# A change to a kernel

A Trainium2 kernel in Tile for eight cores. Each change is traced through the code before it is run; then its result is given, and at the end why.

## The inputs

From the reference program:

~~~python
kernel_name = 'mk_seq_postln_d1_jaxref_r4_d1227e'
~~~

The reference program's inputs, by name, type and shape, before any split over the cores:

~~~text
L0_attn_x: bfloat16 [4, 512, 512]
L0_attn_Wq: bfloat16 [512, 2048]
L0_attn_Wk: bfloat16 [512, 2048]
L0_attn_Wv: bfloat16 [512, 2048]
L0_attn_Wproj: bfloat16 [2048, 512]
L0_attn_q_rms_w: bfloat16 [128]
L0_attn_k_rms_w: bfloat16 [128]
L0_attn_subln_w: bfloat16 [128]
L0_ffn_w_router: bfloat16 [512, 8]
L0_ffn_w_fc: bfloat16 [8, 512, 512]
L0_ffn_w_proj: bfloat16 [8, 512, 512]
~~~

## The kernel

This version passes the check below.

~~~python
import math
import numpy as np
import concourse.bass as bass
from concourse import mybir
BF = mybir.dt.bfloat16
F32 = mybir.dt.float32
AF = mybir.ActivationFunctionType
ALU = mybir.AluOpType
EPS = 1e-5
D = 128
NH = 8
NE = 8
def input_shard_spec():
    return {
        "L0_attn_x": (("core_a", "core_b"), None, None),
        "L0_attn_Wq": (None, "hbm"),
        "L0_attn_Wk": (None, "hbm"),
        "L0_attn_Wv": (None, "hbm"),
        "L0_attn_Wproj": ("hbm", None),
    }
def _slope(h):
    return 2.0 ** (-0.5 * (h + 1))
def _groups(slot):
    if slot < 2:
        return [(j, j + 1, 128 * j + 64) for j in range(4)]
    if slot < 4:
        return [(0, 2, 128), (2, 4, 384)]
    return [(0, 4, 256)]
def _bias_columns():
    cols = {}
    for h in range(NH):
        for i in range(4):
            for (j0, j1, ref) in _groups(h):
                if j1 > i:
                    cols.setdefault((h, 128 * i - ref), len(cols))
    return cols
BCOLS = _bias_columns()
def _bias_table():
    p = np.arange(128, dtype=np.float64)
    t = np.zeros((8, 128, len(BCOLS)), np.float32)
    for r in range(8):
        for (h, delta), c in BCOLS.items():
            t[r, :, c] = _slope(h + 8 * (r % 2)) * (p + delta)
    return t
def _const_matrices():
    c = np.zeros((128, 4, 128), np.float32)
    c[:, 0] = np.eye(128)
    for R in range(8):
        for q in range(16):
            for j in range(2):
                c[R * 16 + q, 1 + j, j * 64 + (R // 2) * 16 + q] = 1.0
    c[:, 3] = 1.0
    return c
def kernel(tc, ins, outs):
    nc = tc.nc
    import ml_dtypes
    x, Wq, Wk, Wv, Wp = (ins["L0_attn_" + n] for n in ("x", "Wq", "Wk", "Wv", "Wproj"))
    out = outs[0]
    nc.scalar.preload_act_table_set("natural_log_exp_and_others")
    pid = nc.sync.partition_id()
    cmat_d = nc.inline_tensor(_const_matrices().astype(ml_dtypes.bfloat16), name="cmat_d")
    btab_d = nc.inline_tensor(_bias_table(), name="btab_d")
    groups = [list(range(8))]
    with (
        tc.sbuf_pool(name="const", bufs=1) as cp,
        tc.sbuf_pool(name="wts", bufs=1) as wp,
        tc.sbuf_pool(name="work", bufs=2) as sp,
        tc.sbuf_pool(name="small", bufs=4) as sm,
        tc.psum_pool(name="ps", bufs=2) as ps,
    ):
        cm = cp.tile([128, 4, 128], BF, name="cm")
        xs = cp.tile([128, 4, 512], BF, name="xs")
        wqs = wp.tile([128, 4, 1024], BF, name="wqs")
        wks = wp.tile([128, 4, 1024], BF, name="wks")
        wvs = wp.tile([128, 4, 1024], BF, name="wvs")
        wps = wp.tile([128, 8, 512], BF, name="wps")
        rw = cp.tile([128, 3], BF, name="rw")
        btab = cp.tile([128, len(BCOLS)], F32, name="btab")
        xr = x[0].rearrange("(a p) c -> p a c", p=128)
        nc.scalar.dma_start(out=cm[:], in_=cmat_d[:])
        nc.sync.dma_start(out=xs[:, 0:2], in_=xr[:, 0:2])
        nc.sync.dma_start(out=xs[:, 2:4], in_=xr[:, 2:4])
        for i, n in enumerate(("q_rms_w", "k_rms_w", "subln_w")):
            nc.scalar.dma_start(out=rw[:, i : i + 1], in_=ins["L0_attn_" + n].rearrange("(p o) -> p o", o=1))
        for hf in range(2):
            s = slice(512 * hf, 512 * hf + 512)
            for t, w in ((wqs, Wq), (wks, Wk), (wvs, Wv)):
                nc.sync.dma_start(out=t[:, :, s], in_=w.rearrange("(a p) c -> p a c", p=128)[:, :, s])
            if hf == 0:
                nc.sync.dma_start(out=btab[:], in_=btab_d[bass.ds(pid, 1)].rearrange("o p c -> (o p) c"))
        nc.sync.dma_start(out=wps[:], in_=Wp.rearrange("(h p) c -> p h c", p=128))
        wr = cp.tile([128, 4, 8], BF, name="wr")
        nc.sync.dma_start(out=wr[:], in_=ins["L0_ffn_w_router"].rearrange("(a p) e -> p a e", p=128))
        wfc, wpj = [], []
        for e in range(NE):
            f = wp.tile([128, 4, 512], BF, name=f"wfc{e}")
            nc.sync.dma_start(out=f[:], in_=ins["L0_ffn_w_fc"][e].rearrange("(a p) d -> p a d", p=128))
            g = wp.tile([128, 4, 512], BF, name=f"wpj{e}")
            nc.sync.dma_start(out=g[:], in_=ins["L0_ffn_w_proj"][e].rearrange("(a p) d -> p a d", p=128))
            wfc.append(f)
            wpj.append(g)
        ident, msel, ones = cm[:, 0], (cm[:, 1], cm[:, 2]), cm[:, 3]
        epst = cp.tile([128, 2], F32, name="epst")
        nc.vector.memset(epst[:, 0:1], EPS)
        nc.vector.memset(epst[:, 1:2], -0.5 * math.log(D))
        eps_c, lsc_c = epst[:, 0:1], epst[:, 1:2]
        wqk = cp.tile([128, 1], F32, name="wqk")
        nc.vector.tensor_mul(wqk[:], rw[:, 0:1], rw[:, 1:2])
        subw = cp.tile([128, 1], F32, name="subw")
        nc.vector.tensor_copy(subw[:], rw[:, 2:3])
        iota8 = cp.tile([128, 8], F32, name="iota8")
        nc.gpsimd.iota(iota8[:], pattern=[[1, 8]], base=0, channel_multiplier=0, allow_small_or_imprecise_dtypes=True)
        xT = cp.tile([128, 4, 512], BF, name="xT")
        for c in range(4):
            tp = ps.tile([128, 512], BF, name="tp", tag="misc")
            for a in range(4):
                nc.tensor.transpose(tp[:, a * 128 : a * 128 + 128], xs[:, a, c * 128 : c * 128 + 128], ident)
            (nc.vector.tensor_copy if c % 2 else nc.scalar.copy)(xT[:, c, :], tp[:])
        vx = cp.tile([128, 4, NH, 129], BF, name="vx")
        nc.vector.memset(vx[:, :, :, 128:129], 1.0)
        yT = [cp.tile([128, 512], BF, name=f"yT{h}") for h in range(NH)]
        state = {}
        def qk(h):
            hs = slice(h * 128, h * 128 + 128)
            qp = ps.tile([128, 512], F32, name="qp", tag="mm")
            for k in range(4):
                nc.tensor.matmul(qp[:], wqs[:, k, hs], xT[:, k, :], start=k == 0, stop=k == 3)
            q2 = sp.tile([128, 512], BF, name="q2")
            nc.scalar.activation(q2[:], qp[:], AF.Square)
            ss = ps.tile([128, 512], F32, name="ss", tag="misc")
            nc.tensor.matmul(ss[:], ones, q2[:], start=True, stop=True)
            lq = sp.tile([128, 512], F32, name="lq")
            nc.scalar.activation(lq[:], ss[:], AF.Ln, bias=eps_c, scale=1.0 / D)
            rq = sp.tile([128, 512], F32, name="rq")
            nc.scalar.activation(rq[:], lq[:], AF.Exp, scale=-0.5)
            qh = sp.tile([128, 512], BF, name="qh")
            nc.vector.scalar_tensor_tensor(qh[:], qp[:], wqk[:], rq[:], ALU.mult, ALU.mult)
            kp = ps.tile([128, 512], F32, name="kp", tag="mm")
            for k in range(4):
                nc.tensor.matmul(kp[:], wks[:, k, hs], xT[:, k, :], start=k == 0, stop=k == 3)
            k2 = sp.tile([128, 512], BF, name="k2")
            nc.scalar.activation(k2[:], kp[:], AF.Square)
            kh = sp.tile([128, 512], BF, name="kh")
            nc.vector.tensor_copy(kh[:], kp[:])
            ks = ps.tile([128, 4], F32, name="ks", tag="misc")
            for i in range(4):
                nc.tensor.matmul(ks[:, i : i + 1], k2[:, i * 128 : i * 128 + 128], ones[:, 0:1], start=True, stop=True)
            lk = sm.tile([128, 4], F32, name="lk")
            nc.scalar.activation(lk[:], ks[:], AF.Ln, bias=eps_c, scale=1.0 / D)
            rk = sm.tile([128, 4], F32, name="rk")
            nc.scalar.activation(rk[:], lk[:], AF.Exp, bias=lsc_c, scale=-0.5)
            state[h] = (qh, kh, rk)
        def vproj(g, i):
            vp = ps.tile([128, 512], F32, name="vp", tag="mm")
            for k in range(4):
                nc.tensor.matmul(vp[:], xT[:, k, i * 128 : i * 128 + 128], wvs[:, k, g * 512 : g * 512 + 512], start=k == 0, stop=k == 3)
            nc.vector.tensor_copy(vx[:, i, 4 * g : 4 * g + 4, 0:128], vp.rearrange("p (h d) -> p h d", h=4))
        def attn(h):
            qh, kh, rk = state.pop(h)
            pts = []
            for i in range(4):
                w = 512 - 128 * i
                sps = ps.tile([128, 512], F32, name="sps", tag="S")
                nc.tensor.matmul(sps[:, 0:w], kh[:, i * 128 : i * 128 + 128], qh[:, i * 128 : 512], start=True, stop=True)
                pt = sp.tile([128, w], BF, name=f"pt{i}")
                for (j0, j1, ref) in _groups(h):
                    a, b = max(j0, i), j1
                    if a >= b:
                        continue
                    col = BCOLS[(h, 128 * i - ref)]
                    sl = slice(128 * (a - i), 128 * (b - i))
                    nc.scalar.activation(pt[:, sl], sps[:, sl], AF.Exp, bias=btab[:, col : col + 1], scale=rk[:, i : i + 1])
                nc.gpsimd.affine_select(out=pt[:, 0:128], in_=pt[:, 0:128], pattern=[[1, 128]], compare_op=ALU.is_ge, fill=0.0, base=0, channel_multiplier=-1)
                pts.append(pt)
            yn = sp.tile([128, 4, 128], BF, name="yn")
            for jj in range(2):
                yp = ps.tile([128, 2, 129], F32, name="yp", tag="y")
                for o in range(2):
                    j = 2 * jj + o
                    for i in range(j + 1):
                        nc.tensor.matmul(yp[:, o, :], pts[i][:, 128 * (j - i) : 128 * (j - i) + 128], vx[:, i, h, :], start=i == 0, stop=i == j)
                rl = sm.tile([128, 2], F32, name="rl")
                nc.vector.reciprocal(rl[:], yp[:, :, 128])
                sq = sm.tile([128, 2], F32, name="sq")
                junk = sp.tile([128, 2, 128], BF, name="junk")
                for o in range(2):
                    nc.scalar.activation(junk[:, o, :], yp[:, o, 0:128], AF.Square, scale=rl[:, o : o + 1], accum_out=sq[:, o : o + 1])
                ly = sm.tile([128, 2], F32, name="ly")
                nc.scalar.activation(ly[:], sq[:], AF.Ln, bias=eps_c, scale=1.0 / D)
                ry = sm.tile([128, 2], F32, name="ry")
                nc.scalar.activation(ry[:], ly[:], AF.Exp, scale=-0.5)
                rr = sm.tile([128, 2], F32, name="rr")
                nc.vector.tensor_mul(rr[:], ry[:], rl[:])
                nc.vector.tensor_tensor(yn[:, 2 * jj : 2 * jj + 2, :], yp[:, :, 0:128], rr[:].unsqueeze(2).broadcast_to([128, 2, 128]), ALU.mult)
            tp = ps.tile([128, 512], BF, name="tp", tag="misc")
            for j in range(4):
                nc.tensor.transpose(tp[:, j * 128 : j * 128 + 128], yn[:, j, :], ident)
            nc.scalar.activation(yT[h][:], tp[:], AF.Copy, scale=subw[:])
        for h in range(NH):
            qk(h)
            if h % 4 == 0:
                for i in range(4):
                    vproj(h // 4, i)
            if h > 0:
                attn(h - 1)
        attn(NH - 1)
        x1T = cp.tile([128, 4, 256], BF, name="x1T")
        x1f, wtok = [], []
        recvs = []
        for pc in range(2):
            part = cp.tile([128, 2, 512], BF, name=f"part{pc}")
            recv = cp.tile([128, 2, 512], BF, name=f"recv{pc}")
            for o in range(2):
                a = 2 * pc + o
                pp = ps.tile([128, 512], F32, name="pp", tag="mm")
                for h in range(NH):
                    nc.tensor.matmul(pp[:], yT[h][:, a * 128 : a * 128 + 128], wps[:, h, :], start=h == 0, stop=h == NH - 1)
                nc.vector.scalar_tensor_tensor(part[:, o, :], xs[:, a, :], 0.5, pp[:], ALU.mult, ALU.add)
            with tc.collective(replica_groups=groups, shared_outs=[recv[:]], sems=1) as cc:
                inc = cc.remote_dma_broadcast_einops(recv[:], part[:], remote_sem=cc.sems[0], rearrange="R (S q) a f -> S (R q) a f")
                cc.wait_inc(cc.sems[0], inc, acquire=[recv[:]])
            recvs.append(recv)
        for pc in range(2):
            recv = recvs[pc]
            xp = ps.tile([128, 512], F32, name="xp", tag="y")
            for j in range(2):
                nc.tensor.matmul(xp[:], msel[j], recv[:, j, :], start=j == 0, stop=j == 1)
            x1 = cp.tile([128, 512], F32, name=f"x1_{pc}")
            x1b = sp.tile([128, 512], BF, name="x1b")
            layernorm(nc, sm, xp, eps_c, [(nc.vector, x1b[:]), (nc.vector, x1[:])])
            tp = ps.tile([128, 512], BF, name="tp", tag="misc")
            for c in range(4):
                nc.tensor.transpose(tp[:, c * 128 : c * 128 + 128], x1b[:, c * 128 : c * 128 + 128], ident)
            nc.scalar.copy(x1T[:, :, pc * 128 : pc * 128 + 128], tp.rearrange("p (c t) -> p c t", c=4))
            lg = ps.tile([128, 8], F32, name="lg", tag="misc")
            for k in range(4):
                nc.tensor.matmul(lg[:], x1T[:, k, pc * 128 : pc * 128 + 128], wr[:, k, :], start=k == 0, stop=k == 3)
            lgs = sm.tile([128, 8], F32, name="lgs")
            nc.vector.tensor_copy(lgs[:], lg[:])
            mx = sm.tile([128, 8], F32, name="mx")
            ix = sm.tile([128, 8], mybir.dt.uint32, name="ix")
            nc.vector.max_with_indices(mx[:], ix[:], lgs[:])
            ixf = sm.tile([128, 2], F32, name="ixf")
            nc.vector.tensor_copy(ixf[:], ix[:, 0:2])
            ed = sm.tile([128, 1], F32, name="ed")
            nc.vector.tensor_sub(ed[:], mx[:, 1:2], mx[:, 0:1])
            nc.scalar.activation(ed[:], ed[:], AF.Exp)
            p1 = sm.tile([128, 2], F32, name="p1")
            nc.vector.tensor_scalar(p1[:, 1:2], ed[:], 1.0, None, ALU.add)
            nc.vector.reciprocal(p1[:, 0:1], p1[:, 1:2])
            nc.vector.tensor_mul(p1[:, 1:2], p1[:, 0:1], ed[:])
            wa = sm.tile([128, 8], F32, name="wa")
            nc.vector.tensor_scalar(wa[:], iota8[:], ixf[:, 0:1], p1[:, 0:1], ALU.is_equal, ALU.mult)
            wb = sm.tile([128, 8], F32, name="wb")
            nc.vector.tensor_scalar(wb[:], iota8[:], ixf[:, 1:2], p1[:, 1:2], ALU.is_equal, ALU.mult)
            wt = cp.tile([128, 8], F32, name=f"wt{pc}")
            nc.vector.tensor_add(wt[:], wa[:], wb[:])
            x1f.append(x1)
            wtok.append(wt)
        for e in range(NE):
            hh = sp.tile([128, 4, 256], BF, name="hh")
            for dp in range(2):
                hp = ps.tile([128, 2, 256], F32, name="hp", tag="S")
                for dd in range(2):
                    d = 2 * dp + dd
                    for k in range(4):
                        nc.tensor.matmul(hp[:, dd, :], wfc[e][:, k, d * 128 : d * 128 + 128], x1T[:, k, :], start=k == 0, stop=k == 3)
                r = sp.tile([128, 2, 256], BF, name="r")
                nc.scalar.activation(r[:], hp[:], AF.Relu)
                nc.vector.tensor_mul(hh[:, 2 * dp : 2 * dp + 2, :], r[:], r[:])
            for tt in range(2):
                yp = ps.tile([128, 512], F32, name="ype", tag="mm")
                for k in range(4):
                    nc.tensor.matmul(yp[:], hh[:, k, tt * 128 : tt * 128 + 128], wpj[e][:, k, :], start=k == 0, stop=k == 3)
                nc.vector.scalar_tensor_tensor(x1f[tt][:], yp[:], wtok[tt][:, e : e + 1], x1f[tt][:], ALU.mult, ALU.add)
        for pc in range(2):
            ob = cp.tile([128, 512], BF, name=f"ob{pc}")
            layernorm(nc, sm, x1f[pc], eps_c, [(nc.vector, ob[:])])
            every = cp.tile([128, 8, 512], BF, name=f"every{pc}")
            with tc.collective(replica_groups=groups, shared_outs=[every[:]], sems=1) as cc:
                inc = cc.remote_dma_broadcast_einops(every[:], ob[:], remote_sem=cc.sems[0], repeat="R p f -> S p R f")
                cc.wait_inc(cc.sems[0], inc, acquire=[every[:]])
            for j in range(2):
                a = 2 * pc + j
                for b in range(4):
                    (nc.sync if b % 2 else nc.scalar).dma_start(
                        out=out[b, a * 128 : a * 128 + 128, :].rearrange("(r q) f -> q r f", q=16),
                        in_=every[j * 64 + b * 16 : j * 64 + b * 16 + 16],
                    )
def layernorm(nc, sm, src, eps_c, dsts):
    st = sm.tile([128, 6], F32, name="st")
    nc.vector.bn_stats(st[:], src[:])
    mv = sm.tile([128, 2], F32, name="mv")
    nc.vector.bn_aggr(mv[:], st[:])
    lv = sm.tile([128, 1], F32, name="lv")
    nc.scalar.activation(lv[:], mv[:, 1:2], AF.Ln, bias=eps_c)
    rv = sm.tile([128, 1], F32, name="rv")
    nc.scalar.activation(rv[:], lv[:], AF.Exp, scale=-0.5)
    for eng, dst in dsts:
        eng.tensor_scalar(dst, src[:], mv[:, 0:1], rv[:], ALU.subtract, ALU.mult)
~~~

## The check

Each version is built for the chip and then run in the instruction-level simulator with its race detector on. The run must end, and the outputs must be finite and agree with the reference within bounds. A version can fail by a data race, a semaphore race, a deadlock, NaN or inf, wrong values, a read of memory that it has not written, or a refusal by the build. The simulator fills memory that was never written with NaN and refuses most reads of bytes that still belong to an earlier tile. Tile gives a tile its slot at its first write; tiles of one tag take their slots in the order in which the code first writes them, while other ready work may be reordered; a deadlock over slots is found when the kernel is built.

## Change 1, to the kernel above

~~~diff
--- before.py
+++ after.py
@@ -4,12 +4,15 @@
 from concourse import mybir
 BF = mybir.dt.bfloat16
 F32 = mybir.dt.float32
+I32 = mybir.dt.int32
 AF = mybir.ActivationFunctionType
 ALU = mybir.AluOpType
+AX = mybir.AxisListType
 EPS = 1e-5
 D = 128
 NH = 8
 NE = 8
+SAFE_W = 34.0 / math.sqrt(D)
 def input_shard_spec():
     return {
         "L0_attn_x": (("core_a", "core_b"), None, None),
@@ -23,24 +26,30 @@
 def _groups(slot):
     if slot < 2:
         return [(j, j + 1, 128 * j + 64) for j in range(4)]
-    if slot < 4:
-        return [(0, 2, 128), (2, 4, 384)]
-    return [(0, 4, 256)]
+    return [(0, 2, 128), (2, 4, 384)]
 def _bias_columns():
     cols = {}
-    for h in range(NH):
+    for h in range(4):
         for i in range(4):
             for (j0, j1, ref) in _groups(h):
                 if j1 > i:
                     cols.setdefault((h, 128 * i - ref), len(cols))
     return cols
 BCOLS = _bias_columns()
-def _bias_table():
+NB = len(BCOLS)
+def _tables():
+    import ml_dtypes
     p = np.arange(128, dtype=np.float64)
-    t = np.zeros((8, 128, len(BCOLS)), np.float32)
+    t = np.zeros((8, 128, NB + 16 + 8), np.float32)
     for r in range(8):
         for (h, delta), c in BCOLS.items():
             t[r, :, c] = _slope(h + 8 * (r % 2)) * (p + delta)
+        for i in range(4):
+            for h in range(4, 8):
+                f = np.exp(_slope(h + 8 * (r % 2)) * (p + 128 * i - 256)).astype(np.float32)
+                t[r, :, NB + 4 * i + h - 4] = f.astype(ml_dtypes.bfloat16).astype(np.float32)
+        for h in range(8):
+            t[r, :, NB + 16 + h] = _slope(h + 8 * (r % 2))
     return t
 def _const_matrices():
     c = np.zeros((128, 4, 128), np.float32)
@@ -59,7 +68,7 @@
     nc.scalar.preload_act_table_set("natural_log_exp_and_others")
     pid = nc.sync.partition_id()
     cmat_d = nc.inline_tensor(_const_matrices().astype(ml_dtypes.bfloat16), name="cmat_d")
-    btab_d = nc.inline_tensor(_bias_table(), name="btab_d")
+    tab_d = nc.inline_tensor(_tables(), name="tab_d")
     groups = [list(range(8))]
     with (
         tc.sbuf_pool(name="const", bufs=1) as cp,
@@ -75,11 +84,13 @@
         wvs = wp.tile([128, 4, 1024], BF, name="wvs")
         wps = wp.tile([128, 8, 512], BF, name="wps")
         rw = cp.tile([128, 3], BF, name="rw")
-        btab = cp.tile([128, len(BCOLS)], F32, name="btab")
+        rwb = cp.tile([128, 2, 128], BF, name="rwb")
+        tab = cp.tile([128, NB + 24], F32, name="tab")
         xr = x[0].rearrange("(a p) c -> p a c", p=128)
+        nc.sync.dma_start(out=xs[:, 0:2], in_=xr[:, 0:2])
         nc.scalar.dma_start(out=cm[:], in_=cmat_d[:])
-        nc.sync.dma_start(out=xs[:, 0:2], in_=xr[:, 0:2])
-        nc.sync.dma_start(out=xs[:, 2:4], in_=xr[:, 2:4])
+        for i, n in enumerate(("q_rms_w", "k_rms_w")):
+            nc.scalar.dma_start(out=rwb[:, i, :], in_=ins["L0_attn_" + n].rearrange("(o p) -> o p", o=1).broadcast_to([128, 128]))
         for i, n in enumerate(("q_rms_w", "k_rms_w", "subln_w")):
             nc.scalar.dma_start(out=rw[:, i : i + 1], in_=ins["L0_attn_" + n].rearrange("(p o) -> p o", o=1))
         for hf in range(2):
@@ -87,7 +98,8 @@
             for t, w in ((wqs, Wq), (wks, Wk), (wvs, Wv)):
                 nc.sync.dma_start(out=t[:, :, s], in_=w.rearrange("(a p) c -> p a c", p=128)[:, :, s])
             if hf == 0:
-                nc.sync.dma_start(out=btab[:], in_=btab_d[bass.ds(pid, 1)].rearrange("o p c -> (o p) c"))
+                nc.sync.dma_start(out=tab[:], in_=tab_d[bass.ds(pid, 1)].rearrange("o p c -> (o p) c"))
+        nc.sync.dma_start(out=xs[:, 2:4], in_=xr[:, 2:4])
         nc.sync.dma_start(out=wps[:], in_=Wp.rearrange("(h p) c -> p h c", p=128))
         wr = cp.tile([128, 4, 8], BF, name="wr")
         nc.sync.dma_start(out=wr[:], in_=ins["L0_ffn_w_router"].rearrange("(a p) e -> p a e", p=128))
@@ -100,141 +112,163 @@
             wfc.append(f)
             wpj.append(g)
         ident, msel, ones = cm[:, 0], (cm[:, 1], cm[:, 2]), cm[:, 3]
-        epst = cp.tile([128, 2], F32, name="epst")
-        nc.vector.memset(epst[:, 0:1], EPS)
-        nc.vector.memset(epst[:, 1:2], -0.5 * math.log(D))
-        eps_c, lsc_c = epst[:, 0:1], epst[:, 1:2]
+        wab = cp.tile([128, 128], F32, name="wab")
+        nc.vector.tensor_mul(wab[:], rwb[:, 0], rwb[:, 1])
+        wmx = cp.tile([128, 2], F32, name="wmx")
+        nc.vector.tensor_reduce(wmx[:, 0:1], wab[:], AX.X, ALU.max, apply_absolute_value=True)
+        safe = cp.tile([128, 1], F32, name="safe")
+        nc.vector.tensor_scalar(safe[:], wmx[:, 0:1], SAFE_W, None, ALU.is_le)
+        unsafe = cp.tile([1, 1], I32, name="unsafe")
+        nc.vector.tensor_scalar(unsafe[:], wmx[0:1, 0:1], SAFE_W, None, ALU.is_gt)
+        wqk0 = cp.tile([128, 1], F32, name="wqk0")
+        nc.vector.scalar_tensor_tensor(wqk0[:], rw[:, 0:1], 1.0 / math.sqrt(D), rw[:, 1:2], ALU.mult, ALU.mult)
         wqk = cp.tile([128, 1], F32, name="wqk")
-        nc.vector.tensor_mul(wqk[:], rw[:, 0:1], rw[:, 1:2])
+        nc.vector.tensor_mul(wqk[:], wqk0[:], safe[:])
         subw = cp.tile([128, 1], F32, name="subw")
-        nc.vector.tensor_copy(subw[:], rw[:, 2:3])
+        nc.vector.tensor_mul(subw[:], rw[:, 2:3], safe[:])
         iota8 = cp.tile([128, 8], F32, name="iota8")
         nc.gpsimd.iota(iota8[:], pattern=[[1, 8]], base=0, channel_multiplier=0, allow_small_or_imprecise_dtypes=True)
-        xT = cp.tile([128, 4, 512], BF, name="xT")
-        for c in range(4):
-            tp = ps.tile([128, 512], BF, name="tp", tag="misc")
-            for a in range(4):
-                nc.tensor.transpose(tp[:, a * 128 : a * 128 + 128], xs[:, a, c * 128 : c * 128 + 128], ident)
-            (nc.vector.tensor_copy if c % 2 else nc.scalar.copy)(xT[:, c, :], tp[:])
+        xT = [cp.tile([128, 4, 256], BF, name=f"xT{p}") for p in range(2)]
+        def xtrans(p):
+            for cc_ in range(2):
+                tp = ps.tile([128, 2, 2, 128], BF, name="tp", tag="misc")
+                for c in range(2):
+                    for o in range(2):
+                        nc.tensor.transpose(tp[:, c, o, :], xs[:, 2 * p + o, (2 * cc_ + c) * 128 : (2 * cc_ + c) * 128 + 128], ident)
+                (nc.vector.tensor_copy if cc_ else nc.scalar.copy)(xT[p][:, 2 * cc_ : 2 * cc_ + 2, :], tp.rearrange("p c o t -> p c (o t)"))
         vx = cp.tile([128, 4, NH, 129], BF, name="vx")
-        nc.vector.memset(vx[:, :, :, 128:129], 1.0)
-        yT = [cp.tile([128, 512], BF, name=f"yT{h}") for h in range(NH)]
-        state = {}
-        def qk(h):
-            hs = slice(h * 128, h * 128 + 128)
-            qp = ps.tile([128, 512], F32, name="qp", tag="mm")
-            for k in range(4):
-                nc.tensor.matmul(qp[:], wqs[:, k, hs], xT[:, k, :], start=k == 0, stop=k == 3)
-            q2 = sp.tile([128, 512], BF, name="q2")
+        nc.gpsimd.memset(vx[:, :, 0:4, 128:129], 1.0)
+        vfac = tab[:, NB : NB + 16].rearrange("p (i h) -> p i h", i=4)
+        nc.gpsimd.tensor_copy(vx[:, :, 4:8, 128], vfac)
+        khT = [cp.tile([128, 2, 512], BF, name=f"kh{u}") for u in range(4)]
+        rkk = [cp.tile([128, 2, 4], F32, name=f"rk{u}") for u in range(4)]
+        yT = [[cp.tile([128, 2, 256], BF, name=f"yT{p}{u}") for u in range(4)] for p in range(2)]
+        qhs = {}
+        def qk(p, u):
+            ts = slice(256 * p, 256 * p + 256)
+            qp = ps.tile([128, 2, 256], F32, name="qp", tag="mm")
+            for o in range(2):
+                for k in range(4):
+                    nc.tensor.matmul(qp[:, o], wqs[:, k, (2 * u + o) * 128 : (2 * u + o) * 128 + 128], xT[p][:, k, :], start=k == 0, stop=k == 3)
+            q2 = sp.tile([128, 2, 256], BF, name="q2")
             nc.scalar.activation(q2[:], qp[:], AF.Square)
-            ss = ps.tile([128, 512], F32, name="ss", tag="misc")
+            kp = ps.tile([128, 2, 256], F32, name="kp", tag="mm")
+            for o in range(2):
+                for k in range(4):
+                    nc.tensor.matmul(kp[:, o], wks[:, k, (2 * u + o) * 128 : (2 * u + o) * 128 + 128], xT[p][:, k, :], start=k == 0, stop=k == 3)
+            ss = ps.tile([128, 2, 256], F32, name="ss", tag="misc")
             nc.tensor.matmul(ss[:], ones, q2[:], start=True, stop=True)
-            lq = sp.tile([128, 512], F32, name="lq")
-            nc.scalar.activation(lq[:], ss[:], AF.Ln, bias=eps_c, scale=1.0 / D)
-            rq = sp.tile([128, 512], F32, name="rq")
+            lq = sp.tile([128, 2, 256], F32, name="lq")
+            nc.scalar.activation(lq[:], ss[:], AF.Ln, bias=EPS, scale=1.0 / D)
+            rq = sp.tile([128, 2, 256], F32, name="rq")
             nc.scalar.activation(rq[:], lq[:], AF.Exp, scale=-0.5)
-            qh = sp.tile([128, 512], BF, name="qh")
+            nc.vector.tensor_copy(khT[u][:, :, ts], kp[:])
+            k2 = sp.tile([128, 2, 256], BF, name="k2")
+            nc.gpsimd.tensor_mul(k2[:], khT[u][:, :, ts], khT[u][:, :, ts])
+            qh = sp.tile([128, 2, 256], BF, name="qh")
             nc.vector.scalar_tensor_tensor(qh[:], qp[:], wqk[:], rq[:], ALU.mult, ALU.mult)
-            kp = ps.tile([128, 512], F32, name="kp", tag="mm")
-            for k in range(4):
-                nc.tensor.matmul(kp[:], wks[:, k, hs], xT[:, k, :], start=k == 0, stop=k == 3)
-            k2 = sp.tile([128, 512], BF, name="k2")
-            nc.scalar.activation(k2[:], kp[:], AF.Square)
-            kh = sp.tile([128, 512], BF, name="kh")
-            nc.vector.tensor_copy(kh[:], kp[:])
-            ks = ps.tile([128, 4], F32, name="ks", tag="misc")
-            for i in range(4):
-                nc.tensor.matmul(ks[:, i : i + 1], k2[:, i * 128 : i * 128 + 128], ones[:, 0:1], start=True, stop=True)
-            lk = sm.tile([128, 4], F32, name="lk")
-            nc.scalar.activation(lk[:], ks[:], AF.Ln, bias=eps_c, scale=1.0 / D)
-            rk = sm.tile([128, 4], F32, name="rk")
-            nc.scalar.activation(rk[:], lk[:], AF.Exp, bias=lsc_c, scale=-0.5)
-            state[h] = (qh, kh, rk)
-        def vproj(g, i):
-            vp = ps.tile([128, 512], F32, name="vp", tag="mm")
-            for k in range(4):
-                nc.tensor.matmul(vp[:], xT[:, k, i * 128 : i * 128 + 128], wvs[:, k, g * 512 : g * 512 + 512], start=k == 0, stop=k == 3)
-            nc.vector.tensor_copy(vx[:, i, 4 * g : 4 * g + 4, 0:128], vp.rearrange("p (h d) -> p h d", h=4))
-        def attn(h):
-            qh, kh, rk = state.pop(h)
-            pts = []
-            for i in range(4):
-                w = 512 - 128 * i
-                sps = ps.tile([128, 512], F32, name="sps", tag="S")
-                nc.tensor.matmul(sps[:, 0:w], kh[:, i * 128 : i * 128 + 128], qh[:, i * 128 : 512], start=True, stop=True)
-                pt = sp.tile([128, w], BF, name=f"pt{i}")
-                for (j0, j1, ref) in _groups(h):
-                    a, b = max(j0, i), j1
-                    if a >= b:
-                        continue
-                    col = BCOLS[(h, 128 * i - ref)]
-                    sl = slice(128 * (a - i), 128 * (b - i))
-                    nc.scalar.activation(pt[:, sl], sps[:, sl], AF.Exp, bias=btab[:, col : col + 1], scale=rk[:, i : i + 1])
-                nc.gpsimd.affine_select(out=pt[:, 0:128], in_=pt[:, 0:128], pattern=[[1, 128]], compare_op=ALU.is_ge, fill=0.0, base=0, channel_multiplier=-1)
-                pts.append(pt)
-            yn = sp.tile([128, 4, 128], BF, name="yn")
-            for jj in range(2):
+            ks = ps.tile([128, 2, 2], F32, name="ks", tag="misc")
+            for o in range(2):
+                for i in range(2):
+                    nc.tensor.matmul(ks[:, o, i : i + 1], k2[:, o, i * 128 : i * 128 + 128], ones[:, 0:1], start=True, stop=True)
+            lk = sm.tile([128, 2, 2], F32, name="lk")
+            nc.scalar.activation(lk[:], ks[:], AF.Ln, bias=EPS, scale=1.0 / D)
+            nc.scalar.activation(rkk[u][:, :, 2 * p : 2 * p + 2], lk[:], AF.Exp, scale=-0.5)
+            qhs[p, u] = qh
+        def vproj(p, g):
+            for o in range(2):
+                i = 2 * p + o
+                vp = ps.tile([128, 4, 128], F32, name="vp", tag="mm")
+                for k in range(4):
+                    nc.tensor.matmul(vp[:], xT[p][:, k, o * 128 : o * 128 + 128], wvs[:, k, g * 512 : g * 512 + 512], start=k == 0, stop=k == 3)
+                if g == 0:
+                    nc.vector.tensor_copy(vx[:, i, 0:4, 0:128], vp[:])
+                else:
+                    nc.vector.tensor_tensor(vx[:, i, 4:8, 0:128], vp[:], vfac[:, i].unsqueeze(2).broadcast_to([128, 4, 128]), ALU.mult)
+        def attn(p, u):
+            qh = qhs.pop((p, u))
+            y1 = sp.tile([128, 2, 2, 128], BF, name="y1")
+            sq = sm.tile([128, 4], F32, name="sq")
+            for o in range(2):
+                h = 2 * u + o
+                pts = []
+                for b in range(p + 1):
+                    sps = ps.tile([128, 2, 256], F32, name="sps", tag="S")
+                    pt = sp.tile([128, 2, 256], BF, name=f"pt{b}")
+                    diag = b == p
+                    for ii in range(2):
+                        i = 2 * b + ii
+                        f = ii if diag else 0
+                        n = 256 - 128 * f
+                        nc.tensor.matmul(sps[:, ii, 0:n], khT[u][:, o, i * 128 : i * 128 + 128], qh[:, o, 128 * f : 256], start=True, stop=True)
+                        rk = rkk[u][:, o, i : i + 1]
+                        if h >= 4:
+                            nc.scalar.activation(pt[:, ii, 0:n], sps[:, ii, 0:n], AF.Exp, scale=rk)
+                        else:
+                            for (j0, j1, ref) in _groups(h):
+                                a, e = max(j0, i, 2 * p), min(j1, 2 * p + 2)
+                                if a >= e:
+                                    continue
+                                col = BCOLS[(h, 128 * i - ref)]
+                                sl = slice(128 * (a - 2 * p - f), 128 * (e - 2 * p - f))
+                                nc.scalar.activation(pt[:, ii, sl], sps[:, ii, sl], AF.Exp, bias=tab[:, col : col + 1], scale=rk)
+                    if diag:
+                        nc.gpsimd.affine_select(out=pt[:, :, 0:128], in_=pt[:, :, 0:128], pattern=[[0, 2], [1, 128]], compare_op=ALU.is_ge, fill=0.0, base=0, channel_multiplier=-1)
+                    pts.append(pt)
                 yp = ps.tile([128, 2, 129], F32, name="yp", tag="y")
-                for o in range(2):
-                    j = 2 * jj + o
+                for jo in range(2):
+                    j = 2 * p + jo
                     for i in range(j + 1):
-                        nc.tensor.matmul(yp[:, o, :], pts[i][:, 128 * (j - i) : 128 * (j - i) + 128], vx[:, i, h, :], start=i == 0, stop=i == j)
+                        f = i % 2 if i // 2 == p else 0
+                        c0 = 128 * (jo - f)
+                        nc.tensor.matmul(yp[:, jo, :], pts[i // 2][:, i % 2, c0 : c0 + 128], vx[:, i, h, :], start=i == 0, stop=i == j)
                 rl = sm.tile([128, 2], F32, name="rl")
                 nc.vector.reciprocal(rl[:], yp[:, :, 128])
-                sq = sm.tile([128, 2], F32, name="sq")
-                junk = sp.tile([128, 2, 128], BF, name="junk")
-                for o in range(2):
-                    nc.scalar.activation(junk[:, o, :], yp[:, o, 0:128], AF.Square, scale=rl[:, o : o + 1], accum_out=sq[:, o : o + 1])
-                ly = sm.tile([128, 2], F32, name="ly")
-                nc.scalar.activation(ly[:], sq[:], AF.Ln, bias=eps_c, scale=1.0 / D)
-                ry = sm.tile([128, 2], F32, name="ry")
-                nc.scalar.activation(ry[:], ly[:], AF.Exp, scale=-0.5)
-                rr = sm.tile([128, 2], F32, name="rr")
-                nc.vector.tensor_mul(rr[:], ry[:], rl[:])
-                nc.vector.tensor_tensor(yn[:, 2 * jj : 2 * jj + 2, :], yp[:, :, 0:128], rr[:].unsqueeze(2).broadcast_to([128, 2, 128]), ALU.mult)
+                nc.vector.tensor_tensor(y1[:, o], yp[:, :, 0:128], rl[:].unsqueeze(2).broadcast_to([128, 2, 128]), ALU.mult)
+                for jo in range(2):
+                    junk = sp.tile([128, 128], BF, name="junk")
+                    c = 2 * o + jo
+                    nc.vector.tensor_tensor_reduce(junk[:], y1[:, o, jo], y1[:, o, jo], 1.0, 0.0, ALU.mult, ALU.add, sq[:, c : c + 1])
+            ly = sm.tile([128, 4], F32, name="ly")
+            nc.scalar.activation(ly[:], sq[:], AF.Ln, bias=EPS, scale=1.0 / D)
+            ry = sm.tile([128, 4], F32, name="ry")
+            nc.scalar.activation(ry[:], ly[:], AF.Exp, scale=-0.5)
+            yn = sp.tile([128, 4, 128], BF, name="yn")
+            nc.gpsimd.tensor_tensor(yn[:], y1.rearrange("p o j d -> p (o j) d"), ry[:].unsqueeze(2).broadcast_to([128, 4, 128]), ALU.mult)
             tp = ps.tile([128, 512], BF, name="tp", tag="misc")
-            for j in range(4):
-                nc.tensor.transpose(tp[:, j * 128 : j * 128 + 128], yn[:, j, :], ident)
-            nc.scalar.activation(yT[h][:], tp[:], AF.Copy, scale=subw[:])
-        for h in range(NH):
-            qk(h)
-            if h % 4 == 0:
-                for i in range(4):
-                    vproj(h // 4, i)
-            if h > 0:
-                attn(h - 1)
-        attn(NH - 1)
-        x1T = cp.tile([128, 4, 256], BF, name="x1T")
-        x1f, wtok = [], []
+            for c in range(4):
+                nc.tensor.transpose(tp[:, c * 128 : c * 128 + 128], yn[:, c, :], ident)
+            nc.vector.tensor_scalar(yT[p][u].rearrange("p o t -> p (o t)"), tp[:], subw[:], None, ALU.mult)
         recvs = []
-        for pc in range(2):
+        def project(pc):
             part = cp.tile([128, 2, 512], BF, name=f"part{pc}")
             recv = cp.tile([128, 2, 512], BF, name=f"recv{pc}")
             for o in range(2):
-                a = 2 * pc + o
                 pp = ps.tile([128, 512], F32, name="pp", tag="mm")
                 for h in range(NH):
-                    nc.tensor.matmul(pp[:], yT[h][:, a * 128 : a * 128 + 128], wps[:, h, :], start=h == 0, stop=h == NH - 1)
-                nc.vector.scalar_tensor_tensor(part[:, o, :], xs[:, a, :], 0.5, pp[:], ALU.mult, ALU.add)
+                    nc.tensor.matmul(pp[:], yT[pc][h // 2][:, h % 2, o * 128 : o * 128 + 128], wps[:, h, :], start=h == 0, stop=h == NH - 1)
+                nc.vector.scalar_tensor_tensor(part[:, o, :], xs[:, 2 * pc + o, :], 0.5, pp[:], ALU.mult, ALU.add)
             with tc.collective(replica_groups=groups, shared_outs=[recv[:]], sems=1) as cc:
                 inc = cc.remote_dma_broadcast_einops(recv[:], part[:], remote_sem=cc.sems[0], rearrange="R (S q) a f -> S (R q) a f")
                 cc.wait_inc(cc.sems[0], inc, acquire=[recv[:]])
             recvs.append(recv)
-        for pc in range(2):
+        x1f, wtok, x1Ts = {}, {}, {}
+        def router(pc):
             recv = recvs[pc]
             xp = ps.tile([128, 512], F32, name="xp", tag="y")
             for j in range(2):
                 nc.tensor.matmul(xp[:], msel[j], recv[:, j, :], start=j == 0, stop=j == 1)
             x1 = cp.tile([128, 512], F32, name=f"x1_{pc}")
             x1b = sp.tile([128, 512], BF, name="x1b")
-            layernorm(nc, sm, xp, eps_c, [(nc.vector, x1b[:]), (nc.vector, x1[:])])
+            layernorm(nc, sm, xp, [(nc.vector, x1b[:]), (nc.vector, x1[:])])
             tp = ps.tile([128, 512], BF, name="tp", tag="misc")
             for c in range(4):
                 nc.tensor.transpose(tp[:, c * 128 : c * 128 + 128], x1b[:, c * 128 : c * 128 + 128], ident)
-            nc.scalar.copy(x1T[:, :, pc * 128 : pc * 128 + 128], tp.rearrange("p (c t) -> p c t", c=4))
+            x1T = cp.tile([128, 4, 128], BF, name=f"x1T{pc}")
+            nc.scalar.copy(x1T[:], tp.rearrange("p (c t) -> p c t", c=4))
             lg = ps.tile([128, 8], F32, name="lg", tag="misc")
             for k in range(4):
-                nc.tensor.matmul(lg[:], x1T[:, k, pc * 128 : pc * 128 + 128], wr[:, k, :], start=k == 0, stop=k == 3)
+                nc.tensor.matmul(lg[:], x1T[:, k], wr[:, k, :], start=k == 0, stop=k == 3)
             lgs = sm.tile([128, 8], F32, name="lgs")
             nc.vector.tensor_copy(lgs[:], lg[:])
             mx = sm.tile([128, 8], F32, name="mx")
@@ -255,27 +289,24 @@
             nc.vector.tensor_scalar(wb[:], iota8[:], ixf[:, 1:2], p1[:, 1:2], ALU.is_equal, ALU.mult)
             wt = cp.tile([128, 8], F32, name=f"wt{pc}")
             nc.vector.tensor_add(wt[:], wa[:], wb[:])
-            x1f.append(x1)
-            wtok.append(wt)
-        for e in range(NE):
-            hh = sp.tile([128, 4, 256], BF, name="hh")
-            for dp in range(2):
-                hp = ps.tile([128, 2, 256], F32, name="hp", tag="S")
-                for dd in range(2):
-                    d = 2 * dp + dd
+            x1f[pc], wtok[pc], x1Ts[pc] = x1, wt, x1T
+        def moe(pc):
+            for e in range(NE):
+                hp = ps.tile([128, 4, 128], F32, name="hp", tag="S")
+                for d in range(4):
                     for k in range(4):
-                        nc.tensor.matmul(hp[:, dd, :], wfc[e][:, k, d * 128 : d * 128 + 128], x1T[:, k, :], start=k == 0, stop=k == 3)
-                r = sp.tile([128, 2, 256], BF, name="r")
+                        nc.tensor.matmul(hp[:, d], wfc[e][:, k, d * 128 : d * 128 + 128], x1Ts[pc][:, k, :], start=k == 0, stop=k == 3)
+                r = sp.tile([128, 4, 128], BF, name="r")
                 nc.scalar.activation(r[:], hp[:], AF.Relu)
-                nc.vector.tensor_mul(hh[:, 2 * dp : 2 * dp + 2, :], r[:], r[:])
-            for tt in range(2):
+                hh = sp.tile([128, 4, 128], BF, name="hh")
+                nc.vector.tensor_mul(hh[:], r[:], r[:])
                 yp = ps.tile([128, 512], F32, name="ype", tag="mm")
                 for k in range(4):
-                    nc.tensor.matmul(yp[:], hh[:, k, tt * 128 : tt * 128 + 128], wpj[e][:, k, :], start=k == 0, stop=k == 3)
-                nc.vector.scalar_tensor_tensor(x1f[tt][:], yp[:], wtok[tt][:, e : e + 1], x1f[tt][:], ALU.mult, ALU.add)
-        for pc in range(2):
+                    nc.tensor.matmul(yp[:], hh[:, k], wpj[e][:, k, :], start=k == 0, stop=k == 3)
+                nc.vector.scalar_tensor_tensor(x1f[pc][:], yp[:], wtok[pc][:, e : e + 1], x1f[pc][:], ALU.mult, ALU.add)
+        def finish(pc):
             ob = cp.tile([128, 512], BF, name=f"ob{pc}")
-            layernorm(nc, sm, x1f[pc], eps_c, [(nc.vector, ob[:])])
+            layernorm(nc, sm, x1f[pc], [(nc.vector, ob[:])])
             every = cp.tile([128, 8, 512], BF, name=f"every{pc}")
             with tc.collective(replica_groups=groups, shared_outs=[every[:]], sems=1) as cc:
                 inc = cc.remote_dma_broadcast_einops(every[:], ob[:], remote_sem=cc.sems[0], repeat="R p f -> S p R f")
@@ -287,13 +318,106 @@
                         out=out[b, a * 128 : a * 128 + 128, :].rearrange("(r q) f -> q r f", q=16),
                         in_=every[j * 64 + b * 16 : j * 64 + b * 16 + 16],
                     )
-def layernorm(nc, sm, src, eps_c, dsts):
+        def slow_attention():
+            slope = tab[:, NB + 16 : NB + 24]
+            yS = sp.tile([128, NH, 512], BF, name="yS", bufs=1)
+            for h in range(NH):
+                hs = slice(h * 128, h * 128 + 128)
+                nrm = []
+                for w, sc in ((wqs, wqk0[:]), (wks, 1.0)):
+                    qp = ps.tile([128, 2, 256], F32, name="qp_s", tag="mm")
+                    for p in range(2):
+                        for k in range(4):
+                            nc.tensor.matmul(qp[:, p], w[:, k, hs], xT[p][:, k, :], start=k == 0, stop=k == 3)
+                    q2 = sp.tile([128, 512], BF, name="q2_s", bufs=1)
+                    nc.scalar.activation(q2[:], qp.rearrange("p a t -> p (a t)"), AF.Square)
+                    ss = ps.tile([128, 512], F32, name="ss_s", tag="misc")
+                    nc.tensor.matmul(ss[:], ones, q2[:], start=True, stop=True)
+                    rq = sp.tile([128, 512], F32, name="rq_s", bufs=1)
+                    nc.scalar.activation(rq[:], ss[:], AF.Ln, bias=EPS, scale=1.0 / D)
+                    nc.scalar.activation(rq[:], rq[:], AF.Exp, scale=-0.5)
+                    qn = sp.tile([128, 512], BF, name="qn_s")
+                    nc.vector.scalar_tensor_tensor(qn[:], qp.rearrange("p a t -> p (a t)"), sc, rq[:], ALU.mult, ALU.mult)
+                    nrm.append(qn)
+                qn, kn = nrm
+                vv = sp.tile([128, 4, 128], BF, name="vv_s", bufs=1)
+                vp = ps.tile([128, 4, 128], F32, name="vp_s", tag="mm")
+                for i in range(4):
+                    for k in range(4):
+                        nc.tensor.matmul(vp[:, i], xT[i // 2][:, k, (i % 2) * 128 : (i % 2) * 128 + 128], wvs[:, k, hs], start=k == 0, stop=k == 3)
+                nc.vector.tensor_copy(vv[:], vp[:])
+                tpy = ps.tile([128, 512], BF, name="tpy_s", tag="y")
+                for j in range(4):
+                    n = 128 * j + 128
+                    sps = ps.tile([128, 512], F32, name="sps_s", tag="S")
+                    nc.tensor.matmul(sps[:, 0:n], qn[:, j * 128 : j * 128 + 128], kn[:, 0:n], start=True, stop=True)
+                    dm = sp.tile([128, 512], F32, name="dm_s", bufs=1)
+                    nc.gpsimd.iota(dm[:], pattern=[[1, 512]], base=-128 * j, channel_multiplier=-1, allow_small_or_imprecise_dtypes=True)
+                    sc = sp.tile([128, 512], F32, name="sc_s", bufs=1)
+                    nc.vector.scalar_tensor_tensor(sc[:, 0:n], dm[:, 0:n], slope[:, h : h + 1], sps[:, 0:n], ALU.mult, ALU.add)
+                    nc.gpsimd.affine_select(out=sc[:, 0:n], in_=sc[:, 0:n], pattern=[[-1, n]], compare_op=ALU.is_ge, fill=-1e30, base=128 * j, channel_multiplier=1)
+                    m = sm.tile([128, 1], F32, name="m_s")
+                    nc.vector.tensor_reduce(m[:], sc[:, 0:n], AX.X, ALU.max, negate=True)
+                    l = sm.tile([128, 1], F32, name="l_s")
+                    pr = sp.tile([128, 512], BF, name="pr_s", bufs=1)
+                    nc.scalar.activation(pr[:, 0:n], sc[:, 0:n], AF.Exp, bias=m[:], accum_out=l[:])
+                    tp = ps.tile([128, 512], BF, name="tp_s", tag="misc")
+                    for i in range(j + 1):
+                        nc.tensor.transpose(tp[:, i * 128 : i * 128 + 128], pr[:, i * 128 : i * 128 + 128], ident)
+                    pT = sp.tile([128, 512], BF, name="pT_s", bufs=1)
+                    nc.vector.tensor_copy(pT[:, 0:n], tp[:, 0:n])
+                    yp = ps.tile([128, 128], F32, name="yp_s", tag="y")
+                    for i in range(j + 1):
+                        nc.tensor.matmul(yp[:], pT[:, i * 128 : i * 128 + 128], vv[:, i], start=i == 0, stop=i == j)
+                    nc.vector.reciprocal(l[:], l[:])
+                    y1 = sp.tile([128, 128], F32, name="y1_s", bufs=1)
+                    nc.vector.tensor_scalar(y1[:], yp[:], l[:], None, ALU.mult)
+                    s2 = sm.tile([128, 1], F32, name="s2_s")
+                    yj = sp.tile([128, 128], BF, name="yj_s", bufs=1)
+                    nc.scalar.activation(yj[:], y1[:], AF.Square, accum_out=s2[:])
+                    nc.scalar.activation(s2[:], s2[:], AF.Ln, bias=EPS, scale=1.0 / D)
+                    nc.scalar.activation(s2[:], s2[:], AF.Exp, scale=-0.5)
+                    nc.vector.tensor_scalar(yj[:], y1[:], s2[:], None, ALU.mult)
+                    nc.tensor.transpose(tpy[:, j * 128 : j * 128 + 128], yj[:], ident)
+                nc.vector.tensor_scalar(yS[:, h], tpy[:], rw32[:], None, ALU.mult)
+            for a in range(4):
+                pp = ps.tile([128, 512], F32, name="pp_s", tag="mm")
+                for h in range(NH):
+                    nc.tensor.matmul(pp[:], yS[:, h, a * 128 : a * 128 + 128], wps[:, h, :], start=h == 0, stop=h == NH - 1)
+                nc.vector.scalar_tensor_tensor(xs[:, a, :], pp[:], 2.0, xs[:, a, :], ALU.mult, ALU.add)
+        rw32 = cp.tile([128, 1], F32, name="rw32")
+        nc.vector.tensor_copy(rw32[:], rw[:, 2:3])
+        xtrans(0)
+        xtrans(1)
+        E = mybir.EngineType
+        flag = nc.values_load(unsafe[0:1, 0:1], engines=[E.PE, E.Activation, E.DVE, E.Pool], min_val=0, max_val=1)
+        with tc.If(flag > 0):
+            slow_attention()
+        for p in range(2):
+            qk(p, 0)
+            vproj(p, 0)
+            for u in range(4):
+                if u < 3:
+                    qk(p, u + 1)
+                    if u == 1:
+                        vproj(p, 1)
+                elif p == 0:
+                    pass
+                attn(p, u)
+            project(p)
+        router(0)
+        moe(0)
+        router(1)
+        finish(0)
+        moe(1)
+        finish(1)
+def layernorm(nc, sm, src, dsts):
     st = sm.tile([128, 6], F32, name="st")
     nc.vector.bn_stats(st[:], src[:])
     mv = sm.tile([128, 2], F32, name="mv")
     nc.vector.bn_aggr(mv[:], st[:])
     lv = sm.tile([128, 1], F32, name="lv")
-    nc.scalar.activation(lv[:], mv[:, 1:2], AF.Ln, bias=eps_c)
+    nc.scalar.activation(lv[:], mv[:, 1:2], AF.Ln, bias=EPS)
     rv = sm.tile([128, 1], F32, name="rv")
     nc.scalar.activation(rv[:], lv[:], AF.Exp, scale=-0.5)
     for eng, dst in dsts:
~~~

### Trace

1. The diff, hunk by hunk.
- Header: `I32`, `AX`, `SAFE_W = 34/sqrt(128)`, about 3.005.
- `_groups`: slots 4-7 lose their own group. `BCOLS` covers heads 0-3. `_tables` adds 16 factor columns and 8 slope columns.
- Loads: `rwb` (broadcast weights), `tab` in place of `btab`, and `xs[:, 2:4]` loaded later.
- Constants: `epst` is gone. `wab`, `wmx`, `safe`, `unsafe` and `wqk0` are new, and `subw` is multiplied by `safe`.
- `xT` becomes two tiles. `vx` column 128 holds factors for heads 4-7.
- `qk` and `attn` work per token half `p` and head pair `u`, with `khT`, `rkk` and `yT[p][u]`; `vproj` works per half `p` and head group `g`.
- `project`, `router`, `moe` and `finish` become functions per half.
- `slow_attention` sits under `tc.If(flag > 0)`.
- Every `bias=eps_c` becomes `bias=EPS`.

2. Table columns. Slots 0 and 1: delta is `128*i - 128*j - 64` with j >= i, so 4 values each. Slots 2 and 3: -384, -256, -128, 0, so 4 each. NB = 16 and `tab` is [128, 40]. The factor index `NB + 4*i + h - 4` matches `rearrange("p (i h) -> p i h", i=4)`. The slopes start at NB+16 and end at NB+24. The indices agree.

3. Is each bias column looked up present? Head 2, p=1, i=0: group (2,4,384) gives a=2, e=4, f=0, key (2,-384), slice 0:256. Group (0,2) gives a=2, e=2 and is skipped. Head 0, p=1, i=3: j=3, a=3, e=4, f=1, slice 0:128, key (0,-64). All keys exist.

4. Are unwritten parts of `pt` read? In the diagonal block ii=1 writes only columns 0:128. `affine_select` touches `pt[:, :, 0:128]`, written for both ii. The PV read uses `c0 = 128*(jo - f)`: at i=2p+1 only jo=1 occurs, so c0=0; at i=2p, c0 is 0 or 128, both written. The mask value `t - p >= 0` is right for both blocks, since the pattern step over ii is 0 and each starts at its own diagonal. No unwritten byte is read.

5. Can the factored exponent overflow? Head 4, even core: slope 2^-2.5 = 0.177, times at most 255 gives 45. `SAFE_W` bounds the score by sqrt(128)*3.005 = 34. The product is e^79, and a sum of 512 adds e^6.2, giving e^85.3, below fp32's e^88.7. On the low side e^-79 is still normal. Heads 0-1: 0.707*63 = 45 at the diagonal; heads 2-3: 0.354*127 = 45. The range holds. `vfac` is rounded to bf16 in the table, so numerator and denominator use the same factor.

6. Scaling. The old `lsc_c` put D^-0.5 into `rk`; now `wqk0` carries `1.0 / math.sqrt(D)` through `qh`. The factor is applied once.

7. PSUM. The tags are still mm, misc, S and y, 2 slots each: 8 banks. `qp` and `kp` are 2048 bytes; `yp` is 1032; `hp` [128,4,128] F32 is 2048. Several accumulation groups share a bank, as in `qp[:, o]`, and the Trainium skill's PSUM page says a first matmul clears the bits of the whole bank. Group o=0 ends with k=3 before o=1 starts, so the cleared bits belong to a finished sum. `ks`, `yp`, `hp` and `vp_s` follow the same sequence.

8. Could slots form a cycle? In `qk`, `qp` is held until `qh`, which needs `ss` (misc) and `rq`; `kp` takes the second mm slot and is freed by the copy to `khT`. Neither needs a third mm tile. Two `qh` tiles are live when `qk(p,u+1)` precedes `attn(p,u)`, and the pool has 2. In the slow path `yp_s` j=0 is written first, then `tpy_s`; `yp_s` j=1 reuses the slot of j=0, already read by `y1_s`. `tpy_s` holds one slot through j=3. This closes.

9. Coverage before reads. `vx[:, i, 0:4]` is written by `vproj(p,0)` before `attn(p,0)`, and `4:8` by `vproj(p,1)` at u=1 before u=2. `attn(1,u)` reads keys i=0..3: halves 0 and 1 of `khT[u]` and `rkk[u]` are both filled by then. `yT[p][u]` is laid out (o, jo*128+t), from c = 2*o+jo, and `project` reads `[:, h % 2, o*128...]`. `rw32` is written before `slow_attention()` is called.

10. Engine legality. GpSimd runs `k2` from `khT`, `yn` from `y1` and `ry`, and the `vx` column writes: all SBUF. Vector instructions with a PSUM source have at most one PSUM tensor: `vp` with `vfac`, `qp` with `rq`, `yp` with `rl`. `tensor_tensor_reduce` accumulates into F32 `sq`. Every narrow write into PSUM is a PE transpose, in even dense runs.

11. `bias=EPS`: is an immediate legal? The Trainium skill's ScalarE page says scale and bias are immediates or [128,1] pointer operands. The hardware form exists. Whether the builder turns this particular float into an operand is not settled by the printed lines, so a residual refusal risk remains.

12. SBUF sum. Weights: 3*8192 + 8192 + 16*4096 = 98304. Constants: about 68.3 KB, including `every` 16384, `vx` 8256, `khT` 8192 and `yT` 8192. Work with two buffers: about 29.2 KB. Slow tiles: `yS` 8192 plus about 13 KB. With small tiles about 200 KB in all, against 212992 bytes usable. The slack exceeds 10 KB.

13. The conditional. `unsafe` is written by Vector as int32 before `values_load`. The block uses PE, Activation, DVE and Pool, exactly the engines listed; it holds no DMA. If untaken, nothing outside reads its tiles: `xs` is already loaded, and `xT` and `wqk` come from outside. If taken, `wqk` and `subw` become 0, the fast path yields yT = 0 with finite exponentials, and `xs += 2*pp` makes `0.5*xs` carry the projection. Both branches give the right sum. `xT` is built by both `xtrans` calls ahead of the update, and `vproj` uses `xT`, so the update does not leak in. Tile supplies the waits around the block.

14. Collectives. There are four, each with its own `sems=1`, in the order recv0, recv1, every0, every1 on all cores. Does moving recv0's wait ahead of p=1 work create a cycle? Its increments come from peers' sends of `part0`, which need only p=0 work on each peer. No p=1 result feeds it. `every0` depends on `moe(0)`, which depends on recv0 alone. No cycle.

15. MoE halves. `x1Ts[pc]`, `wtok[pc]` and `x1f[pc]` are filled by `router(pc)` before `moe(pc)`, and `finish(pc)` follows it. `hh[:, k]` is [128,128], and `wpj[e][:, k]` gives N=512. Extra bf16 rounding in `y1` and `k2` is of the size already present.

16. Weighing. The riskiest new access is the conditional block's update of `xs` and its slot use; it closes through `subw` times `safe` and the matching engine list. The remaining doubt is builder acceptance of `bias=EPS`, `values_load` and `tensor_tensor_reduce`, where no printed line shows a refusal. The forecast is a pass.

Verdict before the run: it passes the check (chance of passing: 70 in 100).

### Result

The version was refused by the build.

~~~text
ValueError: Not enough space for pool "work" with 49.25 kb per partition, max_allocated=0 in MemoryType.SB. There was 45.09375 kb per partition left
Pool allocated at kernel.py:98
~~~

## Trying a fix

The build says that pool "work" needs 49.25 kb per partition and has 45.09375 left. Step 12 misadds: its own parts exceed 212992. Recounted, the fast tiles of `sp` take 29184 bytes with two buffers. `slow_attention`, which the change added, takes 21248, of which `yS` is 8192. The sum of 50432 bytes is 49.25 kb exactly, so each name holds its own slots. The shortfall is 4256 bytes. Pool "small" is entered later, and its twenty names at 32 bytes and four buffers likely need 2560 more. A repair has to free about 6816 bytes. The slow tiles are dead when the fast path starts, so `q2_s`, `rq_s`, `qn_s`, `dm_s` and `sc_s` can use the equally large slots of `q2`, `rq`, `qh` and `lq`. That frees 9216 bytes and changes no value.

~~~diff
--- before.py
+++ after.py
@@ -330,12 +330,12 @@
                         for k in range(4):
                             nc.tensor.matmul(qp[:, p], w[:, k, hs], xT[p][:, k, :], start=k == 0, stop=k == 3)
-                    q2 = sp.tile([128, 512], BF, name="q2_s", bufs=1)
+                    q2 = sp.tile([128, 512], BF, name="q2_s", tag="q2")
                     nc.scalar.activation(q2[:], qp.rearrange("p a t -> p (a t)"), AF.Square)
                     ss = ps.tile([128, 512], F32, name="ss_s", tag="misc")
                     nc.tensor.matmul(ss[:], ones, q2[:], start=True, stop=True)
-                    rq = sp.tile([128, 512], F32, name="rq_s", bufs=1)
+                    rq = sp.tile([128, 512], F32, name="rq_s", tag="rq")
                     nc.scalar.activation(rq[:], ss[:], AF.Ln, bias=EPS, scale=1.0 / D)
                     nc.scalar.activation(rq[:], rq[:], AF.Exp, scale=-0.5)
-                    qn = sp.tile([128, 512], BF, name="qn_s")
+                    qn = sp.tile([128, 512], BF, name="qn_s", tag="qh")
                     nc.vector.scalar_tensor_tensor(qn[:], qp.rearrange("p a t -> p (a t)"), sc, rq[:], ALU.mult, ALU.mult)
                     nrm.append(qn)
@@ -352,7 +352,7 @@
                     sps = ps.tile([128, 512], F32, name="sps_s", tag="S")
                     nc.tensor.matmul(sps[:, 0:n], qn[:, j * 128 : j * 128 + 128], kn[:, 0:n], start=True, stop=True)
-                    dm = sp.tile([128, 512], F32, name="dm_s", bufs=1)
+                    dm = sp.tile([128, 512], F32, name="dm_s", tag="lq")
                     nc.gpsimd.iota(dm[:], pattern=[[1, 512]], base=-128 * j, channel_multiplier=-1, allow_small_or_imprecise_dtypes=True)
-                    sc = sp.tile([128, 512], F32, name="sc_s", bufs=1)
+                    sc = sp.tile([128, 512], F32, name="sc_s", tag="lq")
                     nc.vector.scalar_tensor_tensor(sc[:, 0:n], dm[:, 0:n], slope[:, h : h + 1], sps[:, 0:n], ALU.mult, ALU.add)
                     nc.gpsimd.affine_select(out=sc[:, 0:n], in_=sc[:, 0:n], pattern=[[-1, n]], compare_op=ALU.is_ge, fill=-1e30, base=128 * j, channel_multiplier=1)
~~~

The pool falls to 41216 bytes, 40.25 kb, which leaves 4.84 kb for the 2.5 kb of "small". Two slots per tag suffice: `dm_s` and `sc_s` are one pair per j, and the two `qn_s` tiles are one pair per head, so no slot cycle arises. Sharing slots across the conditional block is new for SBUF, though the PSUM tags already do it. The main risk is a later fault in the block that the space error hid. Chance of passing: 72 in 100.

The patched version passed the check.

The run confirms that the pools now fit and that the shared slots close no cycle; the patched version was not run on a chip. The patch cures the fault. No run tested any of the five tag lines alone, nor shows whether `slow_attention` was taken. The whole change is kept. Starting the next `dm_s` or `sc_s` still waits for earlier tiles, as the single buffers did.

## Why change 1 failed

The rule is one of space: every tag of a pool keeps its slots for the pool's whole life, so the tags that only `slow_attention` uses count whether or not the `tc.If` is taken. The Trainium skill's SBUF page gives about 208 KiB usable per partition. Before the change "work" had no such block, and its tiles came to 32768 bytes.

On a chip. The build refuses this version, so no program exists and nothing reaches a chip.

The trace in hindsight. Step 12 went wrong: "With small tiles about 200 KB in all, against 212992 bytes usable". Its addends were right: in bytes they are 98304, 68352 (written as about 68.3 KB), 29184 (about 29.2 KB), 8192 and 13056 (about 13 KB). Their sum is 217088, which is 4096 above its own limit, even without the small tiles. "The slack exceeds 10 KB" followed from a total that the addends do not give. Adding them in bytes would have shown the refusal before the run.

Step 16 named builder acceptance of `bias=EPS`, `values_load` and `tensor_tensor_reduce` as the remaining doubt. All three also stand in the patched version, which passed, so they were not the obstacle.

To carry over. When a change adds a fallback branch with its own tiles, add every SBUF pool that is open at the same time in bytes, counting for each tag its largest tile times its slots, whether or not the branch is taken. A branch tile that shares a tag adds nothing if it is no larger than that tag's slots. Then carry out the final addition against the per-partition limit.
